# A change to a kernel

A Trainium2 kernel in Tile. Each change is traced through the code before it is run; then its result is given, and at the end why.

## The inputs

From the reference program:

~~~python
kernel_name = 'mk_gnn_resnorm_d1_gnn_r16_4ca5b6'
~~~

The reference program's inputs, by name, type and shape:

~~~text
x: float32 [3125, 768]
src: int32 [53125]
dst: int32 [53125]
edge_type_3: int32 [53125]
L0_gnn_W1: float32 [3, 768, 768]
L0_gnn_q1: float32 [768, 4]
L0_gnn_k1: float32 [768, 4]
L0_gnn_b1: float32 [768]
L0_gnn_W2: float32 [3, 768, 768]
L0_gnn_q2: float32 [768, 1]
L0_gnn_k2: float32 [768, 1]
L0_gnn_b2: float32 [768]
~~~

## The kernel

This version passes the check below. Parts that the changes do not touch are left out, as marked.

~~~python
from contextlib import ExitStack
import concourse.bass as bass
import concourse.tile as tile
from concourse import mybir
from concourse._compat import with_exitstack
from concourse.masks import make_identity
F32 = mybir.dt.float32
F32R = mybir.dt.float32r
F16 = mybir.dt.float16
BF = mybir.dt.bfloat16
I32 = mybir.dt.int32
AF = mybir.ActivationFunctionType
ALU = mybir.AluOpType
AX = mybir.AxisListType
ENG = mybir.EngineType
PSUM = bass.MemoryType.PSUM
DRAM = bass.MemoryType.DRAM
P = 128
NEG_SLOPE = 0.2
EPS = 1e-16
LN_EPS = 1e-5
BIG = float(2**100)
NOWHERE = 1 << 13
GRP = 8
def _index(ap):
    return bass.IndirectOffsetOnAxis(ap=ap, axis=0)
SL = 17
CAP = SL * P
# ... lines 29 to 35 stand in the diff
    tc: tile.TileContext,
    x: bass.AP,
    src: bass.AP,
    dst: bass.AP,
    etype: bass.AP,
    layers,
    out: bass.AP,
):
    nc = tc.nc
    N, D = x.shape
    R = layers[0]["W"].shape[0]
    E = src.shape[0]
    NB = (N + P - 1) // P
    NP = NB * P
    DT = D // P
    HALF = D // 2
    l1, l2 = layers
    H1 = l1["H"]
    F1 = D // H1
    EP = 125
    ET = E // EP
    assert EP * ET == E and D % P == 0 and H1 == 4 and l2["H"] == 1 and R == 3
    RW = D + 4
    HW = RW // 2
    CW = F1 + 1
    LL = FRONT + E + BACK
    NK = (NB - 1) * SL + SLF
    V, S, G, T = nc.vector, nc.scalar, nc.gpsimd, nc.tensor
    OOB = float(1 << 20)
    dram = ctx.enter_context(tc.tile_pool(name="fdram", bufs=1, space=DRAM))
    keep = ctx.enter_context(tc.tile_pool(name="keep", bufs=1))
    first_rows = {0: 0, 1: 1, 2: 2}
    ed_d = dram.tile([4, LL], F32, name="ed_d")
    dr_d = dram.tile([1, LL], BF, name="dr_d")
    tab1 = dram.tile([NP * R, RW], F32, name="ftab1")
    tab2 = dram.tile([(N + P) * R, RW], F32, name="ftab2")
    kt1 = dram.tile([NP * R, 4], F32, name="kt1")
    xb_d = dram.tile([NP + P, D], F32, name="xb_d")
    q1_d = dram.tile([NP + P, H1 * R * 3], BF, name="q1_d")
    w2_d = dram.tile([R * DT * P, 2 * D], F32, name="w2_d")
    ident = keep.tile([P, P], F32, name="fident")
    make_identity(nc, ident)
    row = keep.tile([P, P], F32, name="frow")
    G.iota(row, pattern=[[1, P]], base=0, channel_multiplier=0, allow_small_or_imprecise_dtypes=True)
    col = keep.tile([P, 1], F32, name="fcol")
    G.iota(col, pattern=[[0, 1]], base=0, channel_multiplier=1, allow_small_or_imprecise_dtypes=True)
    rel3 = keep.tile([P, R, 3], F32, name="rel3")
    for r in range(R):
        V.memset(rel3[:, r, :], float(r))
    starts = keep.tile([1, 3, 32], I32, name="starts")
    V.memset(starts, 0)
    n_all = keep.tile([P, NB + 1], F32, name="n_all")
    V.memset(n_all, 0.0)
    s_all = keep.tile([P, NB + 1], F32, name="s_all")
    V.memset(s_all, 0.0)
    cols = keep.tile([P, NB + 1], F32, name="cols")
    V.tensor_copy(cols[:, 0:1], col)
    bad = keep.tile([1, 2], F32, name="bad")
    oidx = keep.tile([P, 1], I32, name="oidx")
    flag = keep.tile([1, 1], I32, name="flag")
    ridx = keep.tile([P, NB, SL], I32, name="ridx")
    rfirst = keep.tile([P, len(first_rows), SL], I32, name="rfirst")
    dl = keep.tile([P, NB, SL + 1], F32, name="fdl")
    rel = keep.tile([P, NB, SL], F32, name="rel")
    pall = keep.tile([P, NB, SL, H1], F32, name="pall")
    q2s = keep.tile([P, NB, R, 3], BF, name="q2s")
    wkq2 = keep.tile([P, R * DT, 2], F32, name="wkq2")
    def split3(to, q, work, shape):
        c = work.tile(shape, F32, name="c3", bufs=2)
        V.tensor_copy(to[0], q)
        V.tensor_sub(c, q, to[0])
        V.tensor_copy(to[1], c)
        c2 = work.tile(shape, F32, name="c3", bufs=2)
        V.tensor_sub(c2, c, to[1])
        V.tensor_copy(to[2], c2)
    class Buffers:
        def __init__(self):
            w = [("W", i) for i in range(R * DT)]
            self.waiting = w[:10] + [("x", 0)] + w[10:] + [("x", b) for b in range(1, NB)]
            self.spare = list(range(6))
            self.at = {}
        def __getitem__(self, key):
            t = share[self.at[key]]
            return t if key[0] == "row" else t[:, :D]
# ... lines 120 to 137 left out
    def prepare(work, bank, wide, half):
# ... lines 139 to 154 left out
        def store(to, t):
            G.dma_start(to[FRONT:FRONT + E].rearrange("(p t) -> p t", p=EP), t)
        dB = tile_(F32)
        V.tensor_scalar(dB, di, BIG, None, op0=ALU.mult)
        store(ed_d[1], dB)
        for a, lo_, n in ((front, 0, FRONT), (pad, FRONT + E, BACK)):
            G.dma_start(ed_d[:, lo_:lo_ + n].rearrange("r (p k) -> p r k", p=P), a)
            G.dma_start(dr_d[0, lo_:lo_ + n].rearrange("(p k) -> p k", p=P), padb[:, :n // P])
# ... lines 163 to 165 left out
        V.scalar_tensor_tensor(rx, si, float(R), ti, op0=ALU.mult, op1=ALU.add)
# ... lines 167 to 170 left out
        G.dma_start(win, bass.AP(tensor=c.tensor, offset=c.offset, ap=[[ET, EP], [1, ET + P]]))
# ... lines 172 to 189 left out
        V.tensor_tensor(junk, dB, win[:, P:ET + P], op=ALU.is_equal)
# ... lines 191 to 211 left out
    def split_parts(work, pts, w, name="t"):
        parts = []
        for i, pt in enumerate(pts):
            H, L = (work.tile([P, 2, w if name != "t" else 2 * P], F32R, name=f"{name}{s}{i}",
                              bufs=2 if name == "t" else 1) for s in "HL")
            S.copy(H[:, :, :w], pt[:, :, :w])
# ... lines 218 to 228 left out
    def weights_kq(buf, work, psum, bank, wk, kqs, wH, wL, nodes, more):
# ... lines 230 to 239 left out
        def turn(m):
            raw = [buf["W", 2 * m + c] for c in range(2)]
            pts = transposes(psum, raw)
            for c in range(2):
                i = 2 * m + c
                S.copy(wH[:, i, :D], raw[c])
                (V if i % 3 == 2 else G).tensor_sub(wL[:, i, :D], raw[c], wH[:, i, :D].bitcast(F32))
                buf.free("W", i)
            return split_parts(work, pts, 2 * P)
        def product(m, parts):
# ... lines 250 to 253 left out
            S.copy(sm[:16], pk[:16, :2 * P])
# ... lines 255 to 277 left out
    def nodes_kq(buf, pre, work, psum, bank, wk, kqs, wH, wL, qq, more, edges_ready):
# ... lines 279 to 289 left out
        def product(m, parts):
# ... lines 291 to 294 left out
            S.copy(sm[:48, :w], pk[:48])
            return sm
        def place(m, sm):
# ... lines 298 to 304 left out
            S.copy(g[:, :nb], pb[:, :48 * nb].rearrange("p (c k) -> p c k", c=nb))
# ... lines 306 to 309 left out
            (G if m < NCH - 4 else nc.sync).dma_start(
                kt1[b * P * R:(b + nb) * P * R, :].rearrange("(c p r) h -> p c r h", c=nb, r=R), kk[:, :nb])
            for c in range(nb):
                (G if m < NCH - 4 else V).tensor_add(qq[:, b + c].rearrange("p h r -> p r h"), g4[:, c, 0, :, 1, :],
                                                     g4[:, c, 1, :, 1, :])
        def first(i):
            g, i = divmod(i, 3)
            r, c = divmod(g, 2)
            if i == 0 and c == 0:
                buf.want("row", r)
# ... lines 320 to 328 left out
            o = buf["row", r]
            if c == 0:
                G.memset(o.rearrange("p (h f) -> p h f", h=H1)[:, :, F1:CW], 1.0)
            S.copy(o.rearrange("p (h f) -> p h f", h=H1)[:, 2 * c:2 * c + 2, :F1],
                   po.pop(g)[:, :HALF].rearrange("p (h f) -> p h f", h=2))
            if c == 1:
                nc.scalar.dma_start(tab1[:P * R, :].rearrange("(p r) f -> p r f", r=R)[:, r, :], o)
                buf.free("row", r)
# ... lines 337 to 363 left out
    def base(b):
        return SLF + (b - 1) * SL if b else 0
# ... lines 366 to 369 left out
    ends = {base(b) + slots(b) - 1 for b in range(NB)}
    regs = {}
    def gather_rows(to, tab, b, j):
# ... lines 373 to 375 left out
        return G.indirect_dma_start(out=to, out_offset=None, in_=tab, in_offset=_index(i[:, j:j + 1]),
# ... lines 377 to 397 left out
    def a_load2(work, b):
        s = a_st[b]
        r0 = start(b, regs)
        s["sT"] = work.tile([P, CAP], BF, name="sT", bufs=2)
        nc.sync.dma_start(s["sT"], at(dr_d, 0, 0, [[0, P], [1, CAP]], r0))
# ... lines 403 to 419 left out
    def phase1(pre, work, psum, wH, wL, qq):
# ... lines 421 to 439 left out
        def a_index2(b):
            pT = st[b]["pi"]
            c = SL + 1
            V.tensor_scalar(dl[:, b, :], pT[:, c:2 * c], 1.0 / BIG, n_all[:, b:b + 1], op0=ALU.mult,
                            op1=ALU.subtract)
            inv = work.tile([P, SL], F32, name="inv", bufs=2)
            V.tensor_scalar(inv, dl[:, b, :SL], float(P), OOB, op0=ALU.is_ge, op1=ALU.mult)
# ... lines 447 to 453 left out
        def a_next(b):
            s = st[b]
            pT = s["pi"]
            T.matmul(pT[:, 64:65], ident[0:1, 0:1].to_broadcast([1, P]), dl[0:1, b, slots(b):slots(b) + 1],
# ... lines 458 to 464 left out
            V.tensor_scalar(junk, dl[:, b, :SL], own, 0.0, op0=ALU.is_lt, op1=ALU.add, accum_out=s["cnt"])
        def a_next2(b):
# ... lines 467 to 476 left out
            V.tensor_copy(cols[:, m], low)
# ... lines 478 to 487 left out
        def a_q(b):
            s = st[b]
            V.tensor_scalar(s["sT"], s["sT"], cols[:, b:b + 1], None, op0=ALU.is_equal)
            s["oh"] = work.tile([P, SL, R * 3], F32, name="oh", bufs=2)
            V.tensor_tensor(s["oh"], rel[:, b, :, None].to_broadcast([P, SL, R * 3]),
                            rel3.rearrange("p r s -> p (r s)")[:, None, :].to_broadcast([P, SL, R * 3]),
                            op=ALU.is_equal)
        def a_q2(b):
# ... lines 496 to 499 left out
            for j in range(SL):
                T.matmul(pq[:, j // hs, (j % hs) * nq:(j % hs + 1) * nq], s["sT"][:, j * P:(j + 1) * P],
# ... lines 502 to 529 left out
        def a_scan(b):
# ... lines 531 to 538 left out
            S.activation(s["e"], s["e"], AF.Exp)
# ... lines 540 to 556 left out
        def d_split(b):
            xr, p3 = st.pop(("x", b))
            xT = xt[b].rearrange("p s (c t) n -> p s c (t n)", c=2)
            S.copy(xT[:, 0], p3)
# ... lines 561 to 580 left out
        def d_row(b, r, c):
# ... lines 582 to 586 left out
            S.copy(to, po[:, :HALF].rearrange("p (h f) -> p h f", h=2))
# ... lines 588 to 601 left out
        def w_split(i):
            w = w2.pop(i)
            hl = work.tile([P, 2, D], F32R, name="w2hl", bufs=1)
            S.copy(hl[:, 0, :], w)
# ... lines 606 to 683 left out
    def phase2(work, psum, wH, wL):
# ... lines 685 to 702 left out
        def high(k):
            b, j = slot(k)
            g = gs[k % NG]
            if whole(k):
                sel = work.tile([P, H1, P], F32, name="L", bufs=3)
                for h in range(H1):
                    V.tensor_scalar(sel[:, h], row, dl[:, b, j:j + 1], pall[:, b, j, h:h + 1],
                                    op0=ALU.is_equal, op1=ALU.mult)
                st[k] = sel
                return
            H = work.tile([P, RW], F32R, name="H", bufs=4)
            for h in range(H1):
                c = slice(h * CW, (h + 1) * CW)
                S.activation(H[:, c], g[:, c], AF.Copy, scale=pall[:, b, j, h:h + 1])
            sel = work.tile([P, P], F32R, name="sel", bufs=4)
            (V if k % 3 == 0 else G).tensor_scalar(sel, row, dl[:, b, j:j + 1], None, op0=ALU.is_equal)
            st[k] = [sel, H]
        def low(k):
# ... lines 721 to 725 left out
            L = work.tile([P, RW], F32R, name="L", bufs=3)
# ... lines 727 to 731 left out
        def sums(k):
# ... lines 733 to 736 left out
            if whole(k):
                sel = st.pop(k)
                for h in range(H1):
                    c = slice(h % 2 * CW, (h % 2 + 1) * CW)
                    T.matmul(acc[:, h // 2, c], sel[:, h], gs[k % NG][:, h * CW:(h + 1) * CW], start=False,
                             stop=(k in ends2), skip_group_check=True)
                return
            sel, H, L = st.pop(k)
            for i, a in enumerate((H, L)):
                for c in range(2):
                    T.matmul(acc[:, c, :HW], sel, a[:, c * HW:(c + 1) * HW], start=(j == 0 and i == 0),
# ... lines 748 to 759 left out
        def e_x(b):
            s = blk[b]
            s["ey"] = work.tile([P, D], F32, name="ey", bufs=1)
            S.activation(s["ey"], s["y"], AF.Exp)
# ... lines 764 to 774 left out
        def e_s(b):
# ... lines 776 to 778 left out
            S.copy(hT[:, 0], p3)
# ... lines 780 to 782 left out
            hT = s["hT"].rearrange("p s (c t) n -> p s c (t n)", c=2)
            V.tensor_sub(hT[:, 1], p3, hT[:, 0].bitcast(F32))
        def d_part(b, r, c, i):
            s = blk[b]
            if i == 0:
                s["po", r, c] = psum.tile([P, 512], F32, name="po", bufs=2)
            po, hT = s["po", r, c], s["hT"]
            wd = HW if c == 0 else HALF
            sl = slice(c * HW, c * HW + wd)
            for t in (2 * i, 2 * i + 1):
                for n, (k, w) in enumerate(((0, wH), (0, wL), (1, wH))):
                    T.matmul(po[:, :wd], hT[:, k, t, :], w[:, r * DT + t, sl], start=(t == 0 and n == 0),
                             stop=(t == DT - 1 and n == 2))
        def d_row(b, r, c):
            s = blk[b]
            wd = HW if c == 0 else HALF
            po = s["po", r, c]
            o = s["o"] = rows[(b * R + r) % 3] if c == 0 else s["o"]
            S.copy(o[:, c * HW:c * HW + wd], po[:, :wd])
            if c == 0:
                if r == 0:
                    s["q"] = work.tile([P, R], F32, name="q2", bufs=2)
                V.tensor_copy(s["q"][:, r:r + 1], po[:, HALF + 1:HW])
            else:
                nc.sync.dma_start(nodes(b, tab2.rearrange("(n r) f -> n r f", r=R))[:, r, :], o)
        def d_q(b):
            split3([q2s[:, b, :, i] for i in range(3)], blk[b]["q"], work, [P, R])
        ev = {}
        def when(k, f, *a):
            ev.setdefault(k, []).append((f, a))
        LAG = 8
        first = SLF + LAG - 1
        for d, f in ((0, e_h), (1, e_t), (1, e_s), (1, e_s2)):
            when(first + d, f, order[0])
        for i, b in enumerate(order):
            e = SLF + i * SL + LAG
            if i > 0:
                for d, f in ((0, e_y), (1, e_x), (2, e_h), (3, e_t), (4, e_s), (4, e_s2)):
                    when(e + d, f, b)
            e += 6
            for m in range(6 * R):
                rc = divmod(m // 3, 2)
                k = e + m * SL // (6 * R) if i else first + 2 + m * (SL + 6) // (6 * R)
                when(k, d_part, b, *rc, m % 3)
                if m % 3 == 2:
                    when(k + 1, d_row, b, *rc)
            when(e + 2 + SL, d_q, b)
        for k in range(max(ev) + 1):
            if k < NK:
                gather(k)
            if k in (14, 19, 23, 26, 28):
                next(last_w2, None)
            if 0 <= k - LAG < NK:
                sums(k - LAG)
            if k == first:
                e_y(order[0])
                e_x(order[0])
            if 0 <= k - LAG + 2 < NK:
                low(k - LAG + 2)
            if 0 <= k - LAG + 3 < NK:
                high(k - LAG + 3)
            for f, a in ev.get(k, []):
                f(*a)
            if k == NK + LAG:
                for b in range(len(xbs)):
                    x_load3(b)
    def x_load3(b):
        nc.sync.dma_start(xbs[b % len(xbs)], nodes(b, xb_d))
    def phase3(work, psum):
        for i in range(2):
            xbs.append(work.tile([P, D], F32, name=f"xb3_{i}", bufs=1))
            x_load3(len(xbs) - 1)
        NG = 36
        gs = work.tile([P, NG, RW], F32, name="G", bufs=1)
        als = [work.tile([P, SL + 2], F32, name=f"al2_{i}", bufs=1) for i in range(2)]
        for t in als:
            V.memset(t, 0.0)
        blk = {}
        st = {}
        whole_dep = mybir.DependencyInfo(mybir.DependencyClass.Sync, mybir.DependencyReason.DATA)
# ... lines 863 to 868 stand in the diff
        def a_load(b):
            s = blk[b] = {}
            r0 = start(b, regs)
            s["f"] = work.tile([SL, 3 * P + 1], F32, name="f", bufs=2)
            nc.sync.dma_start(s["f"], at(ed_d, 3, -P - 1, [[P, SL], [1, 3 * P + 1]], r0))
            s["d"] = work.tile([1, CAP], BF, name="d", bufs=2)
            nc.sync.dma_start(s["d"], at(dr_d, 0, 0, [[CAP, 1], [1, CAP]], r0))
        def a_spread(b, i):
            s = blk[b]
# ... lines 878 to 893 stand in the diff
                            op=ALU.is_equal)
        def a_q2(b):
            s = blk[b]
            nq = R * 3
            pq = s["pq"] = psum.tile([P, 512], F32, name="pq", bufs=1)
            for j in range(SL):
                T.matmul(pq[:, j * nq:(j + 1) * nq], s["sT"][:, j * P:(j + 1) * P],
                         q2s[:, b].rearrange("p r s -> p (r s)"), start=True, stop=True)
        def a_q3(b):
            s = blk[b]
            oh = s["oh"]
            V.tensor_mul(oh, oh, s["pq"][:, :SL * R * 3].rearrange("p (j k) -> p j k", j=SL))
            s["qe"] = work.tile([P, SL], F32, name="qe", bufs=2)
            V.tensor_reduce(s["qe"], oh, AX.X, ALU.add)
        def a_alpha(b):
            s = blk[b]
            a = work.tile([P, SL], F32, name="a", bufs=2)
            i = 0
            while i < slots(b):
                c = (base(b) + i) % NG
                n = min(slots(b) - i, NG - c)
                V.tensor_add(a[:, i:i + n], s["qe"][:, i:i + n], gs[:, c:c + n, HALF])
                i += n
            if i < SL:
                V.tensor_copy(a[:, i:], s["qe"][:, i:])
            al = als[b % 2]
            V.scalar_tensor_tensor(al[:, 1:SL + 1], a, NEG_SLOPE, a, op0=ALU.mult, op1=ALU.max)
        def a_turn(b):
            pa = blk[b]["pa"] = psum.tile([P, 512], F32, name="pa", bufs=1)
            for c in range(3):
                T.transpose(pa[:SL, c * P:(c + 1) * P], als[b % 2][:, c:c + SL], ident)
        def a_scan(b):
            s = blk[b]
            pa, f = s["pa"], s["f"]
            F = work.tile([SL, 3 * P], F32, name="F", bufs=1)
            V.tensor_tensor_scan(F, f[:, 0:3 * P], pa[:SL, :3 * P], -3e38, op0=ALU.add, op1=ALU.max)
            B = work.tile([SL, 2 * P], F32, name="B", bufs=1)
            V.tensor_tensor_scan(B[:, ::-1], f[:, P + 1:3 * P + 1][:, ::-1], F[:, P:3 * P][:, ::-1], -3e38,
                                 op0=ALU.add, op1=ALU.max)
            s["e"] = work.tile([SL, P], F32, name="e", bufs=2)
            V.tensor_sub(s["e"], pa[:SL, P:2 * P], B[:, :P])
        def a_exp(b):
            e = blk[b]["e"]
            S.activation(e, e, AF.Exp)
        def a_back(b):
            s = blk[b]
            T.transpose(s["pa"][:, 3 * P:3 * P + SL], s["e"], ident[:SL, :SL])
        def a_put(b):
            s = blk[b]
            s["p"] = work.tile([P, SL], F32, name="p2", bufs=3)
            V.tensor_copy(s["p"], s["pa"][:, 3 * P:3 * P + SL])
            s["np"] = work.tile([P, SL], F32, name="np2", bufs=3)
            V.tensor_scalar(s["np"], s["pa"][:, 3 * P:3 * P + SL], -1.0, None, op0=ALU.mult)
        def whole(k):
            return k % 3 == 0 if late(k) else k * WHOLE[0] % WHOLE[1] < WHOLE[0]
        def late(k):
            return k >= NK - SL
        def high(k):
            b, j = slot(k)
            g = gs[:, k % NG, :]
            p = blk[b]["p"][:, j:j + 1]
            if whole(k):
                sel = work.tile([P, P], F32, name="selp", bufs=4)
                S.activation(sel, row, AF.Abs, bias=dl[:, b, j:j + 1], scale=-1.0)
                S.activation(sel, sel, AF.Relu, bias=p, scale=blk[b]["np"][:, j:j + 1])
                st[k] = [sel, g]
                return
# ... lines 961 to 967 stand in the diff
                return
            b, j = slot(k)
            g = gs[:, k % NG, :]
            L = work.tile([P, RW], F32R, name="L", bufs=3)
            V.scalar_tensor_tensor(L, g, blk[b]["p"][:, j:j + 1], st[k][1].bitcast(F32), op0=ALU.mult, op1=ALU.subtract)
            st[k].append(L)
        def sums(k):
            b, j = slot(k)
            sel, *parts = st.pop(k)
            if j == 0:
                blk[b]["acc"] = psum.tile([P, 2, 512], F32, name="acc", bufs=2)
            acc = blk[b]["acc"]
            for i, a in enumerate(parts):
                for c in range(2):
                    T.matmul(acc[:, c, :HW], sel, a[:, c * HW:(c + 1) * HW], start=(j == 0 and i == 0),
                             stop=(k in ends and i == len(parts) - 1))
        def e_y(b):
            s = blk[b]
            acc = s["acc"]
            rz = work.tile([P, 1], F32, name="rz", bufs=2)
            V.tensor_scalar(rz, acc[:, 1, D + 2 - HW:D + 3 - HW], EPS, None, op0=ALU.add)
            V.reciprocal(rz, rz)
            y = s["y"] = xbs[b % len(xbs)]
            yc = y.rearrange("p (c f) -> p c f", c=2)
            V.scalar_tensor_tensor(yc, acc[:, :, :HALF], rz, yc, op0=ALU.mult, op1=ALU.add)
        def e_n(b):
            s = blk[b]
            y = s["y"]
            stats = work.tile([P, 2, V.BN_STATS_DIM], F32, name="stats", bufs=2)
            for c in range(2):
                V.bn_stats(stats[:, c, :], y[:, c * HALF:(c + 1) * HALF])
            s["mv"] = work.tile([P, V.BN_AGGR_DIM], F32, name="mv", bufs=2)
            V.bn_aggr(s["mv"], stats)
            s["sd"] = work.tile([P, 1], F32, name="sd", bufs=2)
            V.tensor_scalar(s["sd"], s["mv"][:, 1:2], LN_EPS, None, op0=ALU.add)
        def e_sd(b):
            sd = blk[b]["sd"]
            S.activation(sd, sd, AF.Sqrt)
        def e_low(b):
            s = blk[b]
            sd = s["sd"]
            V.reciprocal(sd, sd)
            s["low"] = work.tile([P, 1], F32, name="low", bufs=2)
            V.scalar_tensor_tensor(s["low"], s["mv"][:, 0:1], -1.0, sd, op0=ALU.mult, op1=ALU.mult)
        def e_out(b):
            s = blk[b]
            y = s["y"]
            S.activation(y, y, AF.Identity, bias=s["low"], scale=s["sd"])
            if b == NB - 1:
                i = G.indirect_dma_start(out=out, out_offset=_index(oidx), in_=y, in_offset=None, bounds_check=N - 1,
                                         oob_is_err=False)
            elif b == 0:
                i = nc.sync.dma_start(out[0:P, :], y)
            else:
                n = nc.sync.value_load(starts[0:1, 2, b:b + 1], min_val=0, max_val=N - P)
                i = nc.sync.dma_start(out[bass.ds(n, P), :], y)
            if b > 0:
                tc.add_manual_dep(i.ins, stored[-1].name, whole_dep, reason="the next group's rows go over this one's")
            stored.append(i.ins)
        ev = {}
        def when(k, f, *a):
            ev.setdefault(k, []).append((f, a))
        LAG = SL + 11
        for b in range(NB):
            when(max(base(b) - 12, 0), a_load, b)
            for i in range(5):
                when(max(base(b) - 4, 2) + 2 * i, a_spread, b, i)
                when(max(base(b) - 4, 2) + 1 + 2 * i, a_spread2, b, i)
            for d, f in ((10, a_q), (11, a_q2), (12, a_q3)):
                when(max(base(b) - 4, 2) + d, f, b)
            e = base(b) + slots(b)
            for d, f in ((2, a_alpha), (3, a_turn), (4, a_scan), (5, a_exp), (6, a_back), (7, a_put)):
                when(e + d, f, b)
            if b + len(xbs) < NB:
                when(e + LAG + 20, x_load3, b + len(xbs))
            for d, f in ((1, e_y), (2, e_n), (5, e_sd), (6, e_low), (8, e_out)):
                when(e + LAG + d, f, b)
        for k in range(max(ev) + 1):
            if k < NK:
                gather(k)
            if 0 <= k - LAG < NK:
                sums(k - LAG)
            for f, a in ev.get(k, []):
                f(*a)
            if 0 <= k - LAG + 2 < NK:
                low(k - LAG + 2)
            if 0 <= k - LAG + 3 < NK:
                high(k - LAG + 3)
    with tc.manual_schedule():
        with tc.tile_pool(name="share", bufs=1) as pool:
            share = [pool.tile([P, RW], F32, name=f"share{i}") for i in range(9)]
            two = pall.rearrange("p b j h -> p (b j h)")
            xbs = [t[:, :D] for t in share] + [two[:, i * D:(i + 1) * D] for i in range(2)]
            with tc.tile_pool(name="wbuf", bufs=1) as wbuf:
                wH = wbuf.tile([P, R * DT, D + 2], F32R, name="wH")
                wL = wbuf.tile([P, R * DT, D + 2], F32R, name="wL")
                with tc.tile_pool(name="pre", bufs=1) as pre:
                    qq = pre.tile([P, NB, H1, R], F32, name="qq")
                    with tc.tile_pool(name="work0", bufs=1) as work, tc.tile_pool(
                        name="psum0", bufs=1, space=PSUM
                    ) as psum:
                        bank = psum.tile([P, 512], F32, name="bank")
                        bits = prepare(work, bank, share[8], share[6].bitcast(BF))
                        def more(n):
                            for _ in range(n):
                                next(bits, None)
                        buf = Buffers()
                        more(1)
                        wk, kqs = (work.tile([P, DT, P], F32R, name=n) for n in ("wk", "kqs"))
                        def edges_ready():
                            more(100)
                            a_load(pre, 0)
                        turns = nodes_kq(buf, pre, work, psum, bank, wk, kqs, wH, wL, qq, more, edges_ready)
                        weights_kq(buf, work, psum, bank, wk, kqs, wH, wL, next(turns), more)
                        next(turns)
                    with tc.tile_pool(name="work1", bufs=1) as work, tc.tile_pool(
                        name="psum1", bufs=1, space=PSUM
                    ) as psum:
                        phase1(pre, work, psum, wH, wL, qq)
                with tc.tile_pool(name="work2", bufs=1) as work, tc.tile_pool(name="psum2", bufs=1, space=PSUM) as psum:
                    phase2(work, psum, wH, wL)
            with tc.tile_pool(name="work3", bufs=1) as work, tc.tile_pool(name="psum3", bufs=1, space=PSUM) as psum:
                phase3(work, psum)
    return nc.values_load(flag, min_val=0, max_val=1 << 24)
@with_exitstack
def kernel_body(
    ctx: ExitStack,
    tc: tile.TileContext,
    x: bass.AP,
    src: bass.AP,
    dst: bass.AP,
    etype: bass.AP,
    layers,
    out: bass.AP,
):
    nc = tc.nc
    N, D = x.shape
    R = layers[0]["W"].shape[0]
    E = src.shape[0]
    NB = (N + P - 1) // P
    NP = NB * P
    DT = D // P
    HALF = D // 2
    EP = 125
    ET = E // EP
    assert EP * ET == E and D % P == 0
    NS = (E + NB * P) // P + 1
    NSP = (NS + GRP - 1) // GRP * GRP
    GG, GJ = 17, 25
    assert GG * GJ == ET
    dram = ctx.enter_context(tc.tile_pool(name="dram", bufs=1, space=DRAM))
    const = ctx.enter_context(tc.tile_pool(name="const", bufs=1))
    wpool = ctx.enter_context(tc.tile_pool(name="wpool", bufs=1))
# ... lines 1121 to 1124 left out
    row = const.tile([P, P], F32, name="row")
    nc.gpsimd.iota(row, pattern=[[1, P]], base=0, channel_multiplier=0,
                   allow_small_or_imprecise_dtypes=True)
    col = const.tile([P, 1], F32, name="col")
    nc.gpsimd.iota(col, pattern=[[0, 1]], base=0, channel_multiplier=1,
                   allow_small_or_imprecise_dtypes=True)
    rec = const.tile([P, NS, 4], I32, name="rec")
    dl = const.tile([P, NS], F32, name="dl")
# ... lines 1133 to 1149 left out
    def attention_weights(ly, w, kq, work, psum):
        H = ly["H"]
        for r in range(R):
            for t in range(DT):
                wT = work.tile([P, DT, P], F32, name="wT")
                for g in range(2):
# ... lines 1156 to 1158 left out
                    nc.scalar.copy(wT[:, 3 * g:3 * g + 3, :].rearrange("p a b -> p (a b)"), pt[:, :3 * P])
# ... lines 1160 to 1163 left out
                nc.scalar.copy(w[:, t, r, :, HALF:HALF + H], pk[:, :2 * H].rearrange("p (s h) -> p s h", s=2))
    def table_rows(ly, work):
        H = ly["H"]
        F = D // H
        rows = [work.tile([P, D + 2 * H], F32, name=f"row{i}", bufs=1) for i in range(3)]
# ... lines 1169 to 1171 left out
    def dense(ly, block, w, rows, tab, qtab, work, psum, before=None):
# ... lines 1173 to 1179 left out
        for b in range(NB):
# ... lines 1181 to 1185 left out
            for g in range(2):
# ... lines 1187 to 1189 left out
                nc.scalar.copy(xT[:, 3 * g:3 * g + 3, :].rearrange("p a b -> p (a b)"), pt[:, :3 * P])
            qt = work.tile([P, R, 4], F32, name="qt", bufs=2)
            for r in range(R):
                o = rows[n_rows % 3]
                n_rows += 1
                for c in range(2):
# ... lines 1196 to 1205 left out
                    nc.scalar.copy(to, feats)
                    if c == 0:
                        nc.scalar.copy(o[:, RW - H:RW], po[:, HALF:CW])
                    else:
                        got = po[:, HALF:CW]
                        nc.scalar.copy(qt[:, r, :], got if H == 4 else got.to_broadcast([P, 4]))
                nc.sync.dma_start(tab[r * NP + b * P:r * NP + (b + 1) * P, :], o)
            nc.sync.dma_start(qtab.rearrange("(r n) h -> n r h", r=R)[b * P:(b + 1) * P], qt)
    def count_edges(prep):
# ... lines 1215 to 1232 left out
        nc.vector.tensor_tensor(oh, blk[:, None, :].to_broadcast([EP, NB, ET]),
                                row[:EP, :NB, None].to_broadcast([EP, NB, ET]), op=ALU.is_equal)
# ... lines 1235 to 1245 left out
        nc.vector.tensor_scalar(below, row[:EP, :EP], col[:EP], None, op0=ALU.is_gt)
# ... lines 1247 to 1249 left out
    def place_edges(prep, psum, erec, oh, s, cnt, below, ones):
# ... lines 1251 to 1262 left out
        base = prep.tile([EP, NB], F32, name="base")
        nc.vector.tensor_scalar(base, start[:EP, :NB], float(P), -1.0, op0=ALU.mult, op1=ALU.add)
        nc.vector.tensor_add(base, base, pc[:EP, 1, :NB])
        nc.vector.tensor_add(s, s, base[:, :, None].to_broadcast([EP, NB, ET]))
# ... lines 1267 to 1278 left out
        for t in range(ET):
            i = nc.gpsimd.indirect_dma_start(out=rec_d, out_offset=_index(to[:, t:t + 1]),
                                             in_=erec[:, t, :], in_offset=None)
            tc.declare_no_dep(i.ins, group="records", reason="no two edges share a row")
# ... lines 1283 to 1285 left out
        nc.gpsimd.iota(ks, pattern=[[1, NS]], base=0, channel_multiplier=0,
# ... lines 1287 to 1294 left out
        for b in range(NB):
            at, end = start[:, b:b + 1], start[:, b + 1:b + 2]
            nc.vector.scalar_tensor_tensor(sb, ks, at, sb, op0=ALU.is_ge, op1=ALU.add)
            nc.vector.scalar_tensor_tensor(first, ks, at, first, op0=ALU.is_equal, op1=ALU.add)
            nc.vector.scalar_tensor_tensor(last, ks1, end, last, op0=ALU.is_equal, op1=ALU.add)
        nc.vector.tensor_scalar(first, first, -4.0 * BIG, None, op0=ALU.mult)
        nc.vector.tensor_scalar(last, last, -float(NOWHERE), float(NOWHERE), op0=ALU.mult, op1=ALU.add)
        nc.vector.scalar_tensor_tensor(last, sb, float(P), last, op0=ALU.mult, op1=ALU.add)
        nc.vector.tensor_scalar(dest, last, col, None, op0=ALU.add)
        return scattered
    def read_slots(prep, psum, scattered):
# ... lines 1306 to 1309 left out
        nc.vector.tensor_copy(dl, rec[:, :, 2])
        for k0 in range(0, NSP, P):
# ... lines 1312 to 1314 left out
            nc.tensor.transpose(pd[:m, :], dl[:, k0:k0 + m], ident)
# ... lines 1316 to 1320 left out
    def edges(ly, tab, qtab, agg, work, psum):
# ... lines 1322 to 1340 left out
        def scores(k):
# ... lines 1342 to 1345 left out
            sT = work.tile([P, P], F32, name="sT", bufs=6)
            nc.vector.tensor_scalar(sT, s["drow"], col, None, op0=ALU.is_equal)
            pen = work.tile([P, P], BF, name="pen", bufs=4)
            nc.vector.tensor_scalar(pen, s["drow"], col, -BIG, op0=ALU.not_equal, op1=ALU.mult)
            sel = work.tile([P, P], F32, name="sel", bufs=7)
            nc.vector.tensor_scalar(sel, row, dl[:, k:k + 1], None, op0=ALU.is_equal)
            s.update(al=al, sT=sT, pen=pen, sel=sel)
# ... lines 1353 to 1374 left out
        def by_edge(k):
            s = st[k]
            pm = psum.tile([P, H], F32, name="pm", bufs=2)
            nc.tensor.matmul(pm, s["sT"], s["m"], start=True, stop=True)
            s.update(pm=pm)
        def weights(k):
# ... lines 1381 to 1386 left out
            for h in range(H):
                nc.scalar.activation(sw[:, h, :], s["sel"], AF.Copy, scale=p[:, h:h + 1])
# ... lines 1389 to 1460 left out
    with tc.tile_pool(name="prep", bufs=1) as prep, tc.tile_pool(name="dwork", bufs=2) as work, tc.tile_pool(
# ... lines 1462 to 1554 left out
~~~

## The check

Each version is built for the chip and then run in the instruction-level simulator with its race detector on. The run must end, and the outputs must be finite and agree with the reference within bounds. A version can fail by a data race, a semaphore race, a deadlock, NaN or inf, wrong values, a read of memory that it has not written, or a refusal by the build. The simulator fills memory that was never written with NaN and refuses most reads of bytes that still belong to an earlier tile. Tile gives a tile its slot at its first write; tiles of one tag take their slots in the order in which the code first writes them, while other ready work may be reordered; a deadlock over slots is found when the kernel is built.

## Change 1, to the kernel above

~~~diff
--- before.py
+++ after.py
@@ -29,7 +29,7 @@
 SLF = 14
 FRONT = 256
 BACK = CAP + P + 256
-WHOLE = (17, 25)
+WHOLE = (19, 25)
 @with_exitstack
 def kernel_body(
     ctx: ExitStack,
@@ -863,6 +863,8 @@
         stored = []
         one = work.tile([1, P], BF, name="one", bufs=1)
         V.memset(one, 1.0)
+        cols_p = psum.tile([P, 512], F32, name="cols_p", bufs=1)[:, :P]
+        V.tensor_copy(cols_p, row)
         def gather(k):
             b, j = slot(k)
             gather_rows(gs[:, k % NG, :], tab2, b, j)
@@ -878,16 +880,15 @@
             if i == 0:
                 s["sT"] = work.tile([P, CAP], BF, name="sT", bufs=1)
             n = min(4, SL - 4 * i) * P
-            bc = psum.tile([P, 512], F32, name="bc", bufs=2)
+            bc = psum.tile([P, 512], F32, name="bc", bufs=1)
             T.matmul(bc[:, :n], one, s["d"][:, 4 * i * P:4 * i * P + n], start=True, stop=True)
             s["bc", i] = bc, n
         def a_spread2(b, i):
             s = blk[b]
             bc, n = s["bc", i]
-            S.copy(s["sT"][:, 4 * i * P:4 * i * P + n], bc[:, :n])
+            V.tensor_scalar(s["sT"][:, 4 * i * P:4 * i * P + n], bc[:, :n], cols[:, b:b + 1], None, op0=ALU.is_equal)
         def a_q(b):
             s = blk[b]
-            V.tensor_scalar(s["sT"], s["sT"], cols[:, b:b + 1], None, op0=ALU.is_equal)
             s["oh"] = work.tile([P, SL, R * 3], F32, name="oh", bufs=2)
             V.tensor_tensor(s["oh"], rel[:, b, :, None].to_broadcast([P, SL, R * 3]),
                             rel3.rearrange("p r s -> p (r s)")[:, None, :].to_broadcast([P, SL, R * 3]),
@@ -961,7 +962,10 @@
             H = work.tile([P, RW], F32R, name="H", bufs=4)
             S.activation(H, g, AF.Copy, scale=p)
             sel = work.tile([P, P], F32R, name="sel", bufs=4)
-            (G if late(k) else V).tensor_scalar(sel, row, dl[:, b, j:j + 1], None, op0=ALU.is_equal)
+            if late(k):
+                G.tensor_scalar(sel, row, dl[:, b, j:j + 1], None, op0=ALU.is_equal)
+            else:
+                V.tensor_scalar(sel, cols_p, dl[:, b, j:j + 1], None, op0=ALU.is_equal)
             st[k] = [sel, H]
         def low(k):
             if whole(k):
~~~

### Trace

Step 1. The hunks in order.
- `WHOLE = (19, 25)`: alters `whole(k)` for k below NK - SL in phase3; phase2 has its own `whole`, whose definition is not printed.
- `cols_p`: a new PSUM tile, tag "cols_p", [P, 512] F32, bufs=1, cut to [:, :P]; VectorE copies `row` into it.
- `bc`: bufs goes from 2 to 1.
- `a_spread2`: the ScalarE copy from `bc` to `sT` becomes a VectorE `is_equal` against `cols[:, b:b + 1]`; `a_q` loses its in-place compare.
- `high`: the VectorE `sel` reads `cols_p` in place of `row`; the GpSimd branch for late k keeps `row`.

Step 2. PSUM space in phase3. The pool psum3 holds these tags. `bc` [P,512] F32 is one bank, now times 1. `pq` is one bank times 1. `pa` is one bank times 1. `acc` [P,2,512] is two banks times 2, so 4. `cols_p` is one bank. The sum is 1+1+1+4+1 = 8 banks, which is 16 KiB per partition. Before it was 2+1+1+4 = 8. The Trainium skill's PSUM page gives 8 banks per partition, so the pool fits exactly. psum0, psum1 and psum2 are closed by their `with` blocks before phase3 opens psum3. The space question closes.

Step 3. Is `WHOLE[0]` used in a way that breaks at 19? `whole(k)` is `k * 19 % 25 < 19`. For k=0: 0, true. k=1: 19, false. k=2: 38%25=13, true. k=3: 57%25=7, true. k=4: 76%25=1, true. k=5: 95%25=20, false. k=6: 114%25=14, true. Nineteen of every 25 slots are whole. `high`, `low` and the count of parts in `sums` all follow the same function: whole gives `[sel, g]`, one part; otherwise `[sel, H]` plus L. In `low`, `if whole(k)` is followed by `return`. The phase2 loop's `whole` stands in an omitted place; whether it reads WHOLE is not printed. The phase2 `sums` whole path is coherent for either value.

Step 4. Slots of `selp` (bufs=4). `high(k)` runs at iteration k+LAG-3 and `sums(k)` at k+LAG. Within an iteration `sums` precedes `high`. When `high(k)` writes its tile, `sums(k-3)` has been issued, so the live tiles are k-2, k-1 and k: three at most, even if all are whole. Four slots suffice. The runs of whole slots grow (2, 3, 4 in a row) but the bound is by distance in k. `sel` and `H`, also bufs=4, see fewer uses. `L` bufs=3: `low(k)` at k+LAG-2, after `sums(k-2)`; at most two live.

Step 5. Precision of the whole path. The matmul of whole slots has `sel` F32 and g F32, so full fp32 is used; the other path splits into F32R high and low parts. More whole slots does not lower accuracy. In one accumulation group both dtypes are mixed, as they already were at 17. The start flag: `start=(j == 0 and i == 0)` and stop at the last part in `ends`. Neither depends on which path a slot takes.

Step 6. `bc` with one buffer. The schedule: `a_spread(b, i)` at s+2i and `a_spread2(b, i)` at s+1+2i, with s = max(base(b)-4, 2). For b=0: s=2, spread at 2, 4, 6, 8, 10; spread2 at 3, 5, 7, 9, 11. So each `bc` is written, read one iteration later, and its slot is asked for again one iteration after that. Between blocks: base(1)=14, so s=10 for b=1, with a_spread(1,0) at 10, and a_spread(0,4) also at 10. Here two blocks overlap.

Step 7. Is the overlap a slot deadlock? At k=10 the event list holds entries in the order of insertion: b=0 first, then b=1. Block 0's at 10: a_spread(0,4). Block 1's at 10: a_spread(1,0). So a_spread(0,4) writes `bc` first and a_spread(1,0) next writes a second `bc` while a_spread2(0,4), the reader of the first, is issued at 11. With bufs=1 the second write must wait for the release of the first tile, and the release depends on all accessors of that tile, including the spread2 issued later.

Step 8. Does anything then depend back? On the TensorE queue, the order is T.matmul(0,4), then T.matmul(1,0), which waits for VectorE's a_spread2(0,4). That instruction stands at iteration 11 on VectorE, ahead of a_spread2(1,0), also at 11 but after it in insertion order. Between the two on VectorE at k=10 and 11: a hang needs a VectorE instruction before a_spread2(0,4) that waits for TensorE work after matmul(1,0). The VectorE work of k=10 and 11 in code order: sums are absent (k-LAG = 10-28 < 0); other events at those iterations are the ones printed. a_q(0) stands at 12, a_q2(0) at 13. `high` starts at k=25. So no VectorE instruction before a_spread2(0,4) needs TensorE output beyond matmul(0,4).

Step 9. But is the order fixed with respect to the code? The whole is under `tc.manual_schedule()`, whose effect on order is not printed beyond its name. If each engine's stream is in code order, then TensorE stalls on matmul(1,0) until VectorE has done a_spread2(0,4), and VectorE reaches it without needing TensorE. The question that remains is whether slot allocation in code order can handle a first write to a tile before the last reader of the previous tile has been issued. A slot scheduler walking strictly in code order would meet matmul(1,0) with the only slot still held by a tile whose reader lies ahead in the walk. By the rule given, a tile gets its slot at its first write, other ready work may be reordered, and deadlock is found at build. VectorE's compare on a separate queue is ready, so per-engine order lets it proceed.

Step 10. Later blocks. base(2)=31, s=27; block 1 spreads at 10, 12, 14, 16, 18, with readers at 11 to 19. Every later block starts 17 apart and lasts 10, so no other overlap occurs. The overlap is only at k=10 and 11. At k=11: a_spread2(0,4), then a_spread2(1,0). Correct order.

Step 11. `sT` with bufs=1. a_spread(1,0) at k=10 with i == 0 makes a new `sT` tile. Its first write is a_spread2(1,0) at 11. Block 0's `sT` is read by a_q2(0), T.matmul, at s+11 = 13. So at k=11 VectorE's a_spread2(1,0) must wait for the release of block 0's `sT`, whose readers are TensorE's matmuls of a_q2(0) at k=13.

Step 12. Trace the cycle. VectorE in code order: a_spread2(0,4) at 11, a_spread2(1,0) at 11, a_q(0) at 12 (writes `oh`), a_q3(0) at 14. TensorE: matmul(0,4), matmul(1,0) at 10, matmul(1,1) at 12, then a_q2(0) at 13. VectorE's a_spread2(1,0) waits for a_q2(0) on TensorE. a_q2(0) sits behind matmul(1,1), issued at 12, which needs the `bc` slot. With bufs=1 that slot is held by (1,0), whose reader is a_spread2(1,0). Thus a_spread2(1,0) waits on a_q2(0), which is behind matmul(1,1), which waits on a_spread2(1,0). That closes a loop.

Step 13. With the two buffers of before: matmul(1,1) at 12 would take the second slot, freed by a_spread2(0,4), and a_q2(0) at 13 could run, releasing `sT`. So the second buffer of `bc` was what kept the loop open, and the drop to one removes it. The order of 12: block 0's a_q and block 1's a_spread(1,1); a_q2(0) is at 13, firmly after. In the old code a_q wrote `sT` in place on VectorE; now a_q no longer does, but a_q2 reads `sT` all the same.

Step 14. Can the scheduler move a_q2(0) ahead of matmul(1,1)? They are independent, both on TensorE; a_q2 needs block 0's `sT` and the `pq` slot, both ready. If other ready work may be reordered the loop opens. Under `manual_schedule`, the name and the hand-placed `ev` table point to code order per engine, which leaves the loop closed.

Step 15. The remaining places. `cols_p` is written once by VectorE before its readers, its operand `row` spans 128 columns and is fp32, legal for a VectorE write to PSUM; the `high` read has one PSUM tensor and a [P,1] SBUF scalar. `a_spread2` reads PSUM `bc` and writes BF16 `sT` in SBUF; `cols[:, b:b + 1]` is F32, filled in phase1. Removing the rounding to BF16 before the compare changes nothing, as the source values `d` are BF16 already. `a_q` touches no `sT`.

Step 16. Weighing. The values, space and operands hold. The one fault found is the loop among `bc` (1 slot), `sT` (1 slot) and the TensorE order at k = 10 to 13, certain if engine order follows the code. It would be met at the build's slot assignment, before any simulation. The forecast is a deadlock, with a remaining chance that a_q2(0) is moved ahead.

Verdict before the run: it deadlocks (chance of passing: 18 in 100).

### Result

The version deadlocked.

~~~text
DeadlockException: Deadlock detected!
Tile f_21364 (needed by I-21365, InstDMACopy from kernel.py::875) is waiting for a slot of tag 'f' (without tag= or offset=, a tile's tag is its name) of pool 'work3' (bufs=2); all of that tag's slots are held by f_21229, f_21242.
Tile bc_21295 (needed by I-21296, InstMatmult from kernel.py::884) is waiting for a slot of tag 'bc' (without tag= or offset=, a tile's tag is its name) of pool 'psum3' (bufs=1); all of that tag's slots are held by bc_21283.
Tile sT_21282 (needed by I-21289, InstTensorScalarPtr from kernel.py::889) is waiting for a slot of tag 'sT' (without tag= or offset=, a tile's tag is its name) of pool 'work3' (bufs=1); all of that tag's slots are held by sT_21239.
If the tiles on a line above must be live at the same time, raise bufs= for their tag or give some of them another tag.
  line 1549, in kernel: with _tile.TileContext(nc) as tc:
~~~

## Trying a fix

Step 12 found this loop. Tile bc_21295, needed by I-21296, waits for bc_21283; sT_21282, needed by I-21289, waits for sT_21239. The f_21364 line is a load likely stalled behind it. Block 1 must spread after block 0's a_q2, which costs no slot.

~~~diff
--- before.py
+++ after.py
@@ -1036,8 +1036,8 @@
             when(max(base(b) - 12, 0), a_load, b)
             for i in range(5):
-                when(max(base(b) - 4, 2) + 2 * i, a_spread, b, i)
-                when(max(base(b) - 4, 2) + 1 + 2 * i, a_spread2, b, i)
+                when(max(base(b), 2) + 2 * i, a_spread, b, i)
+                when(max(base(b), 2) + 1 + 2 * i, a_spread2, b, i)
             for d, f in ((10, a_q), (11, a_q2), (12, a_q3)):
-                when(max(base(b) - 4, 2) + d, f, b)
+                when(max(base(b), 2) + d, f, b)
             e = base(b) + slots(b)
             for d, f in ((2, a_alpha), (3, a_turn), (4, a_scan), (5, a_exp), (6, a_back), (7, a_put)):
~~~

Block 0 keeps iterations 2 to 14. Block 1 first asks for bc at 14 and for sT at 15, after a_q2(0) at 13, so each slot's readers precede its next writer. Later a_q3 falls at base(b) + 12, before a_alpha at about base(b) + 19. No space is added and PSUM stays at 8 banks. The remaining risk is a fault in the new cols_p reads or an omitted line that the deadlock hid. Chance of passing: 87 in 100.

The patched version passed the check.

The pass confirms that the moved events break the wait ring with `bc` and `sT` both at one slot; the patched version was not run on a chip. It cures the fault and keeps the whole change. "Block 1 must spread after block 0's a_q2" is too strong: a second `sT` slot, if it fits, would also open the ring, and with one slot each only the matmul of `a_spread(1,1)` has to stand after `a_q2(0)`. The patch gives up four iterations of lead for block 2 onward, which had no overlap.

## Why change 1 failed

The deciding rule is Tile's, stated in the check: a first write waits for a free slot of its tag, and the build finds a circular wait.

With two `bc` buffers, the matmul of k=12 takes the slot freed by `a_spread2(0,4)`, and `a_q2(0)` follows; that protected the passing kernel, although its blocks 0 and 1 overlapped and its `sT` had one slot.

On a chip. The build stops while the instructions are being ordered, so no program exists and nothing reaches a chip.

The trace in hindsight. The forecast of a deadlock was right, by the right cause: step 12 decided it.

Step 8 holds for the wait of matmul(1,0) alone; the stuck I-21289 stands after `a_spread2(0,4)` and belongs to a later wait. Step 10 holds for the spreads alone; block 0's `a_q`, `a_q2` and `a_q3` at 12, 13 and 14 also fall among block 1's spreads. Step 15 is false for column 0 in "filled in phase1": `V.tensor_copy(cols[:, 0:1], col)` fills it earlier.

Steps 9 and 14 guessed at the effect of `tc.manual_schedule()`; the result shows that `a_q2(0)` was not moved ahead of the blocked matmul. The patched version did not need that move, because block 1's spreads start at 14.

To carry over. When a tag loses a slot in a hand-placed schedule, place neighbouring loop blocks on the step axis, especially where a `max(...)` clamp pulls them together. Check whether a first write that needs a slot of that tag stands ahead, on its engine, of the last reader of another tag whose slots are all held, and whether the slot it needs is freed only after that reader.
